# Final phase: regrouping of the shared-expert blocks, with five run during routing and three after the routed experts, and three engines' loops adapted

A Trainium2 kernel in raw Bass, reviewed for correctness before it was run.

## The reference

~~~python
import numpy as np
import jax
import jax.numpy as jnp
def _softmax(x, axis=-1):
    return jax.nn.softmax(x, axis=axis)
def _gelu(x):
    return jax.nn.gelu(x, approximate=True)
def _silu(x):
    return jax.nn.silu(x)
def _sigmoid(x):
    return jax.nn.sigmoid(x)
def _layernorm(x, axis=-1, eps=1e-05):
    m = jnp.mean(x, axis=axis, keepdims=True)
    v = jnp.var(x, axis=axis, keepdims=True)
    return (x - m) / jnp.sqrt(v + eps)
def _scatter_add(tgt, idx, src, axis=0):
    return tgt.at[idx].add(src)
def _segment_sum(src, seg, n):
    return jax.ops.segment_sum(src, seg, n)
kernel_name = 'mk_flamingo_gated_d2_seqx_r4_841d1a'
def setup_inputs(seed: int=0):
    np.random.seed(seed)
    _w = jnp.asarray
    def _rec_inputs():
        import jax
        import jax.numpy as jnp
        _rk = jax.random.key(seed)
        x = -0.0002928 + 1 * jax.random.normal(jax.random.fold_in(_rk, 1), (16, 256, 256), jnp.float32)
        _lenS = 256 - jax.random.randint(jax.random.fold_in(_rk, 7), (16,), 0, max(1, 256 // 4) + 1, jnp.int32)
        _lenS2 = 77 - jax.random.randint(jax.random.fold_in(_rk, 8), (16,), 0, max(1, 77 // 4) + 1, jnp.int32)
        _ctx_1024P = jax.random.normal(jax.random.fold_in(_rk, 11), (16, 16, 256), jnp.float32)
        _ctx_1024c = jax.random.dirichlet(jax.random.fold_in(_rk, 511), 0.3 * jnp.ones((16,), jnp.float32), (16, 77))
        _ctx_1024t = jnp.einsum('bsk,bkd->bsd', _ctx_1024c, _ctx_1024P)
        _ctx_1024t = _ctx_1024t * jax.lax.rsqrt(jnp.mean(jnp.square(_ctx_1024t)) + 1e-12) * 0.953939
        ctx_1024 = -1.39393e-06 + 0.999914 * (_ctx_1024t + 0.3 * jax.random.normal(jax.random.fold_in(_rk, 611), (16, 77, 256), jnp.float32))
        _g = jax.random.normal(jax.random.fold_in(_rk, 9001), (2, 2), jnp.float32)
        _g = jnp.sign(_g) * jnp.maximum(jnp.abs(_g), 1.0) + (_g == 0) * 1.0
        g_xattn = _g[0]
        g_ffn = _g[1]
        return (x, ctx_1024, g_xattn, g_ffn)
    x, ctx_1024, g_xattn, g_ffn = _rec_inputs()
    def _L0_xattn_setup():
        import jax, jax.numpy as jnp
        import numpy as np
        import math
        NUM_HEADS = 16
        key = jax.random.key(seed)
        ks = jax.random.split(key, 9)
        B, S, D = (2, 512, 256)
        hd = D // NUM_HEADS
        s_in = 1.0 / math.sqrt(D)
        return {'q': jax.random.normal(ks[0], (B, S, D), jnp.float32), 'k': jax.random.normal(ks[1], (B, S, D), jnp.float32), 'v': jax.random.normal(ks[2], (B, S, D), jnp.float32), 'Wq': jax.random.normal(ks[3], (D, D), jnp.float32) * s_in, 'bq': jnp.zeros((D,), jnp.float32), 'Wk': jax.random.normal(ks[4], (D, hd), jnp.float32) * s_in, 'bk': jnp.zeros((hd,), jnp.float32), 'Wv': jax.random.normal(ks[5], (D, hd), jnp.float32) * s_in, 'bv': jnp.zeros((hd,), jnp.float32)}
    _L0_xattn_all = _L0_xattn_setup()
    _L0_xattn_in = {k: v for k, v in _L0_xattn_all.items() if k in ('Wq', 'bq', 'Wk', 'bk', 'Wv', 'bv')}
    del _L0_xattn_all
    def _L0_ffn_setup():
        import jax, jax.numpy as jnp
        import numpy as np
        LN_EPS = 1e-05
        NORM_EPS = 1e-12
        def _layernorm(x, gamma, beta):
            mu = x.mean(axis=-1, keepdims=True)
            var = ((x - mu) ** 2).mean(axis=-1, keepdims=True)
            return (x - mu) * jax.lax.rsqrt(var + LN_EPS) * gamma + beta
        def _l2norm(x, axis):
            n = jnp.sqrt((x ** 2).sum(axis=axis, keepdims=True))
            return x / jnp.maximum(n, NORM_EPS)
        key = jax.random.key(seed)
        ks = jax.random.split(key, 4)
        B, N, D, E, S, H = (64, 64, 256, 16, 16, 64)
        x = jax.random.normal(ks[0], (B, N, D), dtype=jnp.float32)
        mu = jax.random.normal(ks[1], (D, E, S), dtype=jnp.float32) / np.sqrt(D)
        w1 = jax.random.normal(ks[2], (E, D, H), dtype=jnp.float32) * np.sqrt(2.0 / D)
        w2 = jax.random.normal(ks[3], (E, H, D), dtype=jnp.float32) * np.sqrt(2.0 / (H + D))
        return {'x': x, 'ln_gamma': jnp.ones((D,), jnp.float32), 'ln_beta': jnp.zeros((D,), jnp.float32), 'mu': mu, 'scale': jnp.ones((1,), jnp.float32), 'w1': w1, 'b1': jnp.zeros((E, H), jnp.float32), 'w2': w2, 'b2': jnp.zeros((E, D), jnp.float32)}
    _L0_ffn_all = _L0_ffn_setup()
    _L0_ffn_in = {k: v for k, v in _L0_ffn_all.items() if k in ('ln_gamma', 'ln_beta', 'mu', 'scale', 'w1', 'b1', 'w2', 'b2')}
    del _L0_ffn_all
    def _L1_xattn_setup():
        import jax, jax.numpy as jnp
        import numpy as np
        B, S, D, DFF = (4, 512, 256, 1024)
        EPS = 1e-05
        def layernorm(x, gamma, beta):
            mu = jnp.mean(x, axis=-1, keepdims=True)
            var = jnp.var(x, axis=-1, keepdims=True)
            return (x - mu) * jax.lax.rsqrt(var + EPS) * gamma + beta
        def attention(Q, K, V, causal):
            d_k = Q.shape[-1]
            scores = jnp.einsum('bqd,bkd->bqk', Q, K) / jnp.sqrt(jnp.asarray(d_k, Q.dtype))
            if causal:
                q_len, k_len = (scores.shape[-2], scores.shape[-1])
                mask = jnp.tril(jnp.ones((q_len, k_len), dtype=bool))
                scores = jnp.where(mask[None], scores, jnp.asarray(-jnp.inf, scores.dtype))
            w = jax.nn.softmax(scores, axis=-1)
            return jnp.einsum('bqk,bkd->bqd', w, V)
        key = jax.random.key(seed)
        ks = jax.random.split(key, 12)
        sd = 0.02
        return {'y': jax.random.normal(ks[0], (B, S, D), jnp.float32), 'Z': jax.random.normal(ks[1], (B, S, D), jnp.float32), 'w1': jax.random.normal(ks[2], (D, DFF), jnp.float32) * sd, 'b1': jnp.zeros((DFF,), jnp.float32), 'w2': jax.random.normal(ks[3], (DFF, D), jnp.float32) * sd, 'b2': jnp.zeros((D,), jnp.float32), 'g1': jnp.ones((D,), jnp.float32), 'beta1': jnp.zeros((D,), jnp.float32), 'g2': jnp.ones((D,), jnp.float32), 'beta2': jnp.zeros((D,), jnp.float32), 'g3': jnp.ones((D,), jnp.float32), 'beta3': jnp.zeros((D,), jnp.float32)}
    _L1_xattn_all = _L1_xattn_setup()
    _L1_xattn_in = {k: v for k, v in _L1_xattn_all.items() if k in ('w1', 'b1', 'w2', 'b2', 'g1', 'beta1', 'g2', 'beta2', 'g3', 'beta3')}
    del _L1_xattn_all
    def _L1_ffn_setup():
        import jax, jax.numpy as jnp
        import numpy as np
        D = 256
        H = 192
        E = 8
        K = 2
        NS = 2
        ROUTE_SCALE = 1.0
        def _gated_mlp(x, w1, w2):
            h = x @ w1.T
            y, g = jnp.split(h, 2, axis=-1)
            return y * jax.nn.silu(g) @ w2.T
        key = jax.random.key(seed)
        ks = jax.random.split(key, 6)
        s = 0.02
        return {'x': jax.random.normal(ks[0], (2, 256, D), jnp.float32), 'gate_w': jax.random.normal(ks[1], (E, D), jnp.float32) * s, 'W1': jax.random.normal(ks[2], (E, 2 * H, D), jnp.float32) * s, 'W2': jax.random.normal(ks[3], (E, D, H), jnp.float32) * s, 'Ws1': jax.random.normal(ks[4], (2 * NS * H, D), jnp.float32) * s, 'Ws2': jax.random.normal(ks[5], (D, NS * H), jnp.float32) * s}
    _L1_ffn_all = _L1_ffn_setup()
    _L1_ffn_in = {k: v for k, v in _L1_ffn_all.items() if k in ('gate_w', 'W1', 'W2', 'Ws1', 'Ws2')}
    del _L1_ffn_all
    return {'x': x, 'ctx_1024': ctx_1024, 'g_xattn': g_xattn, 'g_ffn': g_ffn, 'L0_xattn_Wq': _L0_xattn_in['Wq'], 'L0_xattn_bq': _L0_xattn_in['bq'], 'L0_xattn_Wk': _L0_xattn_in['Wk'], 'L0_xattn_bk': _L0_xattn_in['bk'], 'L0_xattn_Wv': _L0_xattn_in['Wv'], 'L0_xattn_bv': _L0_xattn_in['bv'], 'L0_ffn_ln_gamma': _L0_ffn_in['ln_gamma'], 'L0_ffn_ln_beta': _L0_ffn_in['ln_beta'], 'L0_ffn_mu': _L0_ffn_in['mu'], 'L0_ffn_scale': _L0_ffn_in['scale'], 'L0_ffn_w1': _L0_ffn_in['w1'], 'L0_ffn_b1': _L0_ffn_in['b1'], 'L0_ffn_w2': _L0_ffn_in['w2'], 'L0_ffn_b2': _L0_ffn_in['b2'], 'L1_xattn_w1': _L1_xattn_in['w1'], 'L1_xattn_b1': _L1_xattn_in['b1'], 'L1_xattn_w2': _L1_xattn_in['w2'], 'L1_xattn_b2': _L1_xattn_in['b2'], 'L1_xattn_g1': _L1_xattn_in['g1'], 'L1_xattn_beta1': _L1_xattn_in['beta1'], 'L1_xattn_g2': _L1_xattn_in['g2'], 'L1_xattn_beta2': _L1_xattn_in['beta2'], 'L1_xattn_g3': _L1_xattn_in['g3'], 'L1_xattn_beta3': _L1_xattn_in['beta3'], 'L1_ffn_gate_w': _L1_ffn_in['gate_w'], 'L1_ffn_W1': _L1_ffn_in['W1'], 'L1_ffn_W2': _L1_ffn_in['W2'], 'L1_ffn_Ws1': _L1_ffn_in['Ws1'], 'L1_ffn_Ws2': _L1_ffn_in['Ws2']}
def reference(x, ctx_1024, g_xattn, g_ffn, L0_xattn_Wq, L0_xattn_bq, L0_xattn_Wk, L0_xattn_bk, L0_xattn_Wv, L0_xattn_bv, L0_ffn_ln_gamma, L0_ffn_ln_beta, L0_ffn_mu, L0_ffn_scale, L0_ffn_w1, L0_ffn_b1, L0_ffn_w2, L0_ffn_b2, L1_xattn_w1, L1_xattn_b1, L1_xattn_w2, L1_xattn_b2, L1_xattn_g1, L1_xattn_beta1, L1_xattn_g2, L1_xattn_beta2, L1_xattn_g3, L1_xattn_beta3, L1_ffn_gate_w, L1_ffn_W1, L1_ffn_W2, L1_ffn_Ws1, L1_ffn_Ws2):
    import jax
    import jax.numpy as jnp
    def _L0_xattn_ref(q, k, v, Wq, bq, Wk, bk, Wv, bv):
        import jax, jax.numpy as jnp
        import numpy as np
        import math
        NUM_HEADS = 16
        B, S, D = q.shape
        H = NUM_HEADS
        hd = D // H
        qp = (q @ Wq + bq).reshape(B, H, S, hd)
        kp = k @ Wk + bk
        vp = v @ Wv + bv
        scale = 1.0 / math.sqrt(D)
        att = jnp.einsum('bhsd,btd->bhst', qp, kp) * scale
        att = jax.nn.softmax(att, axis=-1)
        out = jnp.einsum('bhst,btd->bhsd', att, vp)
        out = out.transpose(0, 2, 1, 3).reshape(B, S, D)
        return out
    def _L0_ffn_ref(x, ln_gamma, ln_beta, mu, scale, w1, b1, w2, b2):
        import jax, jax.numpy as jnp
        import numpy as np
        LN_EPS = 1e-05
        NORM_EPS = 1e-12
        def _layernorm(x, gamma, beta):
            mu = x.mean(axis=-1, keepdims=True)
            var = ((x - mu) ** 2).mean(axis=-1, keepdims=True)
            return (x - mu) * jax.lax.rsqrt(var + LN_EPS) * gamma + beta
        def _l2norm(x, axis):
            n = jnp.sqrt((x ** 2).sum(axis=axis, keepdims=True))
            return x / jnp.maximum(n, NORM_EPS)
        B, N, D = x.shape
        _, E, S = mu.shape
        xn = _layernorm(x, ln_gamma, ln_beta)
        x_unit = _l2norm(xn, axis=-1)
        mu_unit = _l2norm(mu, axis=0)
        logits = jnp.einsum('bnd,des->bnes', x_unit * scale, mu_unit)
        dispatch = jax.nn.softmax(logits, axis=1)
        combine = jax.nn.softmax(logits.reshape(B, N, E * S), axis=-1).reshape(B, N, E, S)
        slot_in = jnp.einsum('bnd,bnes->besd', xn, dispatch)
        h = jax.nn.gelu(jnp.einsum('besd,edh->besh', slot_in, w1) + b1[None, :, None, :], approximate=False)
        slot_out = jnp.einsum('besh,ehd->besd', h, w2) + b2[None, :, None, :]
        out = jnp.einsum('besd,bnes->bnd', slot_out, combine)
        return out
    def _L1_xattn_ref(y, Z, w1, b1, w2, b2, g1, beta1, g2, beta2, g3, beta3):
        import jax, jax.numpy as jnp
        import numpy as np
        B, S, D, DFF = (4, 512, 256, 1024)
        EPS = 1e-05
        def layernorm(x, gamma, beta):
            mu = jnp.mean(x, axis=-1, keepdims=True)
            var = jnp.var(x, axis=-1, keepdims=True)
            return (x - mu) * jax.lax.rsqrt(var + EPS) * gamma + beta
        def attention(Q, K, V, causal):
            d_k = Q.shape[-1]
            scores = jnp.einsum('bqd,bkd->bqk', Q, K) / jnp.sqrt(jnp.asarray(d_k, Q.dtype))
            if causal:
                q_len, k_len = (scores.shape[-2], scores.shape[-1])
                mask = jnp.tril(jnp.ones((q_len, k_len), dtype=bool))
                scores = jnp.where(mask[None], scores, jnp.asarray(-jnp.inf, scores.dtype))
            w = jax.nn.softmax(scores, axis=-1)
            return jnp.einsum('bqk,bkd->bqd', w, V)
        sa = attention(y, y, y, causal=True)
        y = layernorm(y + sa, g1, beta1)
        ca = attention(y, Z, Z, causal=False)
        y = layernorm(y + ca, g2, beta2)
        h = jax.nn.relu(jnp.einsum('bsd,df->bsf', y, w1) + b1)
        ff = jnp.einsum('bsf,fd->bsd', h, w2) + b2
        y = layernorm(y + ff, g3, beta3)
        return y
    def _L1_ffn_ref(x, gate_w, W1, W2, Ws1, Ws2):
        import jax, jax.numpy as jnp
        import numpy as np
        D = 256
        H = 192
        E = 8
        K = 2
        NS = 2
        ROUTE_SCALE = 1.0
        def _gated_mlp(x, w1, w2):
            h = x @ w1.T
            y, g = jnp.split(h, 2, axis=-1)
            return y * jax.nn.silu(g) @ w2.T
        x_shape = x.shape
        xf = x.reshape(-1, D)
        T = xf.shape[0]
        scores = jax.nn.softmax((xf @ gate_w.T).astype(jnp.float32), axis=-1)
        top_vals, top_idx = jax.lax.top_k(scores, K)
        weights = (top_vals * ROUTE_SCALE).astype(x.dtype)
        w_dense = jnp.zeros((T, E), x.dtype).at[jnp.arange(T)[:, None], top_idx].set(weights)
        h = jnp.einsum('td,ehd->teh', xf, W1)
        y, g = jnp.split(h, 2, axis=-1)
        eo = jnp.einsum('teh,edh->ted', y * jax.nn.silu(g), W2)
        z = jnp.einsum('te,ted->td', w_dense, eo)
        z = z + _gated_mlp(xf, Ws1, Ws2)
        return z.reshape(x_shape)
    x = x + jnp.tanh(g_xattn[0]) * _L0_xattn_ref(_layernorm(x, axis=-1), ctx_1024, ctx_1024, L0_xattn_Wq, L0_xattn_bq, L0_xattn_Wk, L0_xattn_bk, L0_xattn_Wv, L0_xattn_bv)
    x = x + jnp.tanh(g_ffn[0]) * _L0_ffn_ref(_layernorm(x, axis=-1), L0_ffn_ln_gamma, L0_ffn_ln_beta, L0_ffn_mu, L0_ffn_scale, L0_ffn_w1, L0_ffn_b1, L0_ffn_w2, L0_ffn_b2)
    x = x + jnp.tanh(g_xattn[1]) * _L1_xattn_ref(_layernorm(x, axis=-1), ctx_1024, L1_xattn_w1, L1_xattn_b1, L1_xattn_w2, L1_xattn_b2, L1_xattn_g1, L1_xattn_beta1, L1_xattn_g2, L1_xattn_beta2, L1_xattn_g3, L1_xattn_beta3)
    x = x + jnp.tanh(g_ffn[1]) * _L1_ffn_ref(_layernorm(x, axis=-1), L1_ffn_gate_w, L1_ffn_W1, L1_ffn_W2, L1_ffn_Ws1, L1_ffn_Ws2)
    return x
_drawn_inputs = setup_inputs
def setup_inputs(seed=0):
    import zlib
    import numpy as np
    out = dict(_drawn_inputs(seed))
    spreads = {'g_ffn': (-1.0, 0.6),
     'L0_xattn_bq': (0.0, 0.8),
     'L0_xattn_bk': (0.0, 2.0),
     'L0_xattn_bv': (0.0, 0.1),
     'L0_ffn_ln_gamma': (1.0, 0.6),
     'L0_ffn_ln_beta': (0.0, 0.8),
     'L0_ffn_b1': (0.0, 0.8),
     'L0_ffn_b2': (0.0, 0.655),
     'L1_xattn_b1': (0.0, 0.1),
     'L1_xattn_b2': (0.0, 0.1),
     'L1_xattn_g1': (1.0, 0.2),
     'L1_xattn_beta1': (0.0, 0.1),
     'L1_xattn_g2': (1.0, 0.2),
     'L1_xattn_beta2': (0.0, 0.1),
     'L1_xattn_g3': (1.0, 0.2),
     'L1_xattn_beta3': (0.0, 0.1)}
    factors = {'L0_ffn_mu': 45.222,
     'L1_ffn_gate_w': 8.0,
     'L1_ffn_W1': 8.0,
     'L1_ffn_W2': 8.0,
     'L1_ffn_Ws1': 8.0,
     'L1_ffn_Ws2': 8.0}
    for name, (base, spread) in spreads.items():
        noise = np.random.default_rng([zlib.crc32(name.encode()), seed]).standard_normal(out[name].shape)
        drawn = base * np.exp(spread * noise) if base else spread * noise
        out[name] = jnp.asarray(drawn.astype(out[name].dtype))
    for name, factor in factors.items():
        out[name] = (out[name] * factor).astype(out[name].dtype)
    return out
~~~

## The kernel before

This version passed the check below.

Parts that the change does not touch are left out, as marked.

~~~python
from contextlib import ExitStack
import concourse.bass as bass
from concourse import mybir
F32 = mybir.dt.float32
F32R = mybir.dt.float32r
F16 = mybir.dt.float16
BF16 = mybir.dt.bfloat16
U32 = mybir.dt.uint32
ALU = mybir.AluOpType
ACT = mybir.ActivationFunctionType
AX = mybir.AxisListType
P = 128
NB, S, D = 16, 256, 256
TT = S // P
KD = D // P
L = 77
G, HD = 16, 16
UG = 8
NE0, NS0, H0 = 16, 16, 64
SLOTS = NE0 * NS0
FF = 1024
FC = FF // P
NE1, H1 = 8, 192
SH = 384
SC = SH // P
CW = 2 * D + D
XW = 2 * 2 * H1 + 2 * D
TB = 512
NBLK = NB * S // TB
BT = TB // P
NT = NB * S // P
TOKENS = NB * S
XT = 2 * NT + NE1 - 1
ROW = D + 2
ROWS = NE1 * TOKENS + 14 * P
FILL = ROWS // P // (NB - 1)
LN_EPS = 1e-5
# ... lines 38 to 82 left out
class Kernel:
# ... lines 84 to 86 left out
    def sb(self, ctx, name, shape, dt=F32):
        return ctx.enter_context(self.nc.sbuf_tensor(name, shape, dt))
    def ps(self, ctx, name, shape, dt=F32):
        return ctx.enter_context(self.nc.psum_tensor(name, shape, dt))
    def sig(self, ctx, name, per=1, step=1):
        sem = ctx.enter_context(self.nc.semaphore(name))
# ... lines 93 to 103 left out
    def build(self):
        nc = self.nc
        self.sorted_rows = nc.dram_tensor("sorted_rows", [ROWS, ROW], F32, kind="Internal").ap()
        self.expert_out = nc.dram_tensor("expert_out", [2 * TOKENS, D], F32, kind="Internal").ap()
# ... lines 108 to 144 left out
    def phase_a(self, c):
# ... lines 146 to 246 left out
        PRE, MID, OUT, MIX = range(4)
# ... lines 248 to 268 left out
        def _(sp):
            def load_x(b):
                sp.dma_start(at(X, b), ins["x"].rearrange("b (t p) d -> p b t d", p=P)[:, b] if isinstance(b, int)
                             else at(ins["x"].rearrange("b (t p) d -> p b t d", p=P), b)).then_inc(x_in.sem, 16)
            def load_ctx(b):
                reuse(sp, kv_mm, b)
# ... lines 275 to 375 left out
        def _(act):
# ... lines 377 to 429 left out
            def xuT_out(b):
                need(act, xut_mm, b)
                reuse(act, lt_mm, b)
                act.copy(xuT[:].rearrange("p k s -> p (k s)"), psR[:]).then_inc(xut_ev.sem, 1)
            def combine(b):
                need(act, nm_done, b, 1)
                reuse(act, ct_mm, b)
# ... lines 437 to 590 left out
        def _(pe):
# ... lines 592 to 651 left out
            def values(b, w):
# ... lines 653 to 661 left out
                W = 3 * (HD + 1)
# ... lines 663 to 703 left out
    def phase_b(self, c):
# ... lines 705 to 738 left out
        def _(act):
            for e in range(NE0):
# ... lines 741 to 745 left out
                if e < 2:
                    act.wait_ge(zero_done.sem, 1)
                else:
                    act.wait_ge(o_mm.sem, e - 1)
                act.wait_ge(h_mm.sem, e + 1)
# ... lines 751 to 788 left out
    def phase_c(self, c):
        nc, ins = self.nc, self.ins
        X, CT, SL, ident = self.X, self.CT, self.SL, self.ident
        sb = lambda n, s, d=F32: self.sb(c, n, s, d)
        sig = lambda n, per=1, step=1: self.sig(c, n, per, step)
        ISQ = float(D) ** -0.5
        YW = D + 2
# ... lines 796 to 806 left out
        E = sb("sa_exp", [P, 3, P])
# ... lines 808 to 818 left out
        for n in ("l3", "la", "lb", "lc"):
            lns[n] = dict(bs=sb(f"bs_{n}", [P, TT, 6]), mv=sb(f"mv_{n}", [P, TT, 2]), rs=sb(f"rs_{n}", [P, TT]),
                          xg=sb(f"xg_{n}", [P, TT, D]) if n != "l3" else None,
                          st=sig(f"st_{n}"), mvd=sig(f"mvd_{n}"), rss=sig(f"rss_{n}", 2), xgd=sig(f"xgd_{n}"),
                          done=sig(f"done_{n}"))
# ... lines 824 to 842 left out
        SELF, CROSS, MLP, LAST = range(4)
        order = [(SELF, "slot_outputs"), (MLP, "mlp_in", 0), (SELF, "so_out"), (CROSS, "y1_center"), (SELF, "mix"),
                 (CROSS, "y1_scale"), (LAST, "residual3"), (CROSS, "turn_y1"), (MLP, "hidden_out", 0),
                 (CROSS, "y1T_out"), (LAST, "stats_c"), (MLP, "mlp_in", 1), (CROSS, "ca_scores"), (SELF, "x2"),
                 (MLP, "hidden_hi", 0), (LAST, "mean_c"), (LAST, "rstd_c"), (MLP, "hidden_lo", 0), (CROSS, "ca_max"),
                 (CROSS, "ca_bias"), (MLP, "hidden_out", 1), (MLP, "mlp_out", 0), (CROSS, "ca_exps"),
                 (SELF, "stats_3"), (CROSS, "turn_pc"), (MLP, "mlp_in", 2), (SELF, "mean_3"), (LAST, "y3_center"),
                 (CROSS, "sums2"), (MLP, "hidden_hi", 1), (SELF, "rstd3"), (CROSS, "pcT_out"), (SELF, "shift3"),
                 (CROSS, "ca_out"), (MLP, "y2_bias"), (MLP, "hidden_out", 2), (SELF, "y0"), (MLP, "hidden_lo", 1),
                 (LAST, "y3_scale"), (MLP, "mlp_out", 1), (SELF, "turn_y"), (CROSS, "residual2"), (SELF, "yT_out"),
                 (MLP, "hidden_hi", 2), (CROSS, "stats_b"), (MLP, "mlp_in", 3), (CROSS, "mean_b"),
                 (CROSS, "y2_center"), (MLP, "hidden_lo", 2), (CROSS, "rstd_b"), (CROSS, "y2_scale"),
                 (MLP, "hidden_out", 3), (SELF, "sa_scores"), (MLP, "mlp_out", 2), (CROSS, "turn_y2"),
                 (SELF, "sa_exps"), (SELF, "mask"), (MLP, "hidden_hi", 3), (CROSS, "y2_hi"), (SELF, "sa_out"),
                 (LAST, "x3"), (MLP, "hidden_lo", 3), (CROSS, "y2_lo"), (SELF, "sums1"), (MLP, "mlp_out", 3),
                 (SELF, "residual1"), (SELF, "stats_a"), (SELF, "mean_a"), (SELF, "rstd_a")]
        block = c.enter_context(nc.Block())
        @block.sync
        def _(sp):
            def load(b):
# ... lines 863 to 865 left out
                if isinstance(b, int):
                    src = SL[:, :, b, :]
                else:
                    src = SL[:, :, bass.ds(b, 1), :].rearrange("p k a s -> p k (a s)")
                sp.dma_start(slT[:], src).then_inc(load_in.sem, 16)
# ... lines 871 to 881 left out
            load_ctx(NB - 1)
            for n in range(SC):
                sp.dma_start(self.stage_shared(n), ins["shared_chunks"][:, n]).then_inc(chunk_in.sem, 16)
            sp.dma_start(self.stage_expert(0), ins["expert_chunks"][:, 0]).then_inc(chunk_in.sem, 16)
            sp.wait_ge(chunk_in.sem, 16 * (SC + 1))
        @block.gpsimd
        def _(pool):
# ... lines 889 to 915 left out
            def hidden_hi(b, q):
                need(pool, h_ev, b, q + 1)
                if q < 2:
                    reuse(pool, f2_mm, b, q + 3)
                else:
                    need(pool, f2_mm, b, q - 1)
                alone(pool)
# ... lines 923 to 926 left out
        def _(act):
# ... lines 928 to 971 left out
            def hidden_out(b, q):
                need(act, h_mm, b, q + 1)
                if q < 2:
                    reuse(act, hl_done, b, q + 3)
                else:
                    need(act, hl_done, b, q - 1)
                for j in range(2):
# ... lines 979 to 1125 left out
        def _(pe):
            def mm(out, lhsT, rhs, start=True, stop=True):
                return pe.matmul(out, lhsT, rhs, start=start, stop=stop)
            def mm3(out, lh, ll, rh, rl, start, stop, shared=False):
                pe.matmul(out, lh, rh, start=start, stop=False, skip_group_check=shared)
                pe.matmul(out, lh, rl, start=False, stop=False, skip_group_check=shared)
                return pe.matmul(out, ll, rh, start=False, stop=stop, skip_group_check=shared)
            def turn4(dst, src):
                for k in range(2):
                    for t in range(2):
                        last = pe.transpose(dst[:, k * S + t * P:k * S + (t + 1) * P], src[:, t, k * P:(k + 1) * P], ident[:])
                return last
            def slot_outputs(b):
                if not isinstance(b, int):
                    need(pe, load_in, b)
                reuse(pe, r1_done, b)
                turn4(psT, SL[:, :, b, :] if isinstance(b, int) else slT).then_inc(so_mm.sem, 1)
            def mix(b):
                need(pe, so_ev, b)
                reuse(pe, r1_done, b)
                weights = CT[:, b] if isinstance(b, int) else combT
                for t in range(TT):
                    for k in range(TT):
# ... lines 1149 to 1179 left out
            def turn_pc(b):
                need(pe, ca_exp, b)
                for t in range(TT):
                    last = pe.transpose(psT2[0:L, t * P:(t + 1) * P], pc[:, t, :], ident[:])
                last.then_inc(pct_mm.sem, 1)
            def ca_out(b):
# ... lines 1186 to 1192 left out
            def mlp_in(b, q):
                if q == 0:
                    need(pe, y2l_ev, b)
                if q < 2:
                    reuse(pe, h_ev, b, q + 3)
                else:
                    need(pe, h_ev, b, q - 1)
                for j in range(2):
# ... lines 1201 to 1219 left out
    def phase_d(self, c):
        nc, ins, ident = self.nc, self.ins, self.ident
        sb = lambda n, s, d=F32: self.sb(c, n, s, d)
        sig = lambda n, per=1, step=1: self.sig(c, n, per, step)
        X = self.X[:].rearrange("p (j a) t d -> p j (a t) d", j=NBLK)
        Y = self.out.rearrange("(j a) (t p) d -> p j (a t) d", p=P, j=NBLK)
        sorted_rows, expert_out = self.sorted_rows, self.expert_out
        early = self.early
        sh, sl = sb("s_weights_hi", [P, SC, CW], F32R), sb("s_weights_lo", [P, SC, CW], F32R)
        eh, el = sb("x_weights_hi", [P, NE1, XW], F32R), sb("x_weights_lo", [P, NE1, XW], F32R)
        router = sb("router", [P, KD, P])
# ... lines 1231 to 1233 left out
        beforeb, onesb = sb("before", [P, P], BF16), sb("ones_b", [P, P], BF16)
        zn = sb("m_z", [P, 3, BT, ROW])
        zf = sb("m_zT", [P, KD, TB])
        zh, zl = sb("m_zT_hi", [P, 2, KD, TB], F32R), sb("m_zT_lo", [P, 2, KD, TB], F32R)
# ... lines 1238 to 1264 left out
        xH = psU
        xY = psA[:].rearrange("p (s a) d -> p s a d", s=2)
        xZ = (psT[:, 0:KD * P].rearrange("p (k q) -> p k q", q=P), psR[:, 0:KD, :])
        filled, made = sig("m_filled"), sig("m_made")
        gate_in, stage_in = sig("m_router_in", 1, 16), [sig(f"m_stage_in{j}", 1, 16) for j in range(2)]
        wsh_done, wsl_done, weh_done, wel_done = sig("m_wsh"), sig("m_wsl"), sig("m_weh"), sig("m_wel")
        st, mvd, rss, zn_done = sig("m_st"), sig("m_mvd"), sig("m_rss"), sig("m_zn")
        zt_mm, zf_ev, zh_done, zl_done, r_mm = sig("m_zt_mm"), sig("m_zf"), sig("m_zh"), sig("m_zl"), sig("m_r_mm")
        top_done, idx_done, pick_done, hits_done = sig("m_top"), sig("m_idx"), sig("m_pick"), sig("m_hits")
        tag_done, rank_mm, place_done, slot_done = sig("m_tag"), sig("m_rank_mm"), sig("m_place"), sig("m_slot")
        sent = [sig(f"m_sent{j}", 1, 16) for j in range(3)]
        up_mm, silu_ev, mul_done, hh_done, hl_done, dn_mm, res_done = (sig(f"m_{n}") for n in ("up_mm", "silu", "mul", "hh", "hl", "dn_mm", "res"))
        t_step = sig("m_table_step")
        table, gate_exp, gate_w = sig("m_table"), sig("m_gate_exp"), sig("m_gate_w")
        xz_in = [sig(f"x_z_in{j}", 1, 16) for j in range(BT)]
        aim_f_done, aim_done = sig("x_aim_f"), sig("x_aim")
        xt_mm, xh_done, xl_done, xu_mm, xs_ev, xm_done = (sig(f"x_{n}") for n in ("zt_mm", "zh", "zl", "up_mm", "silu", "mul"))
        xht_mm, xhh_done, xhl_done, xd_mm, xo_ev = (sig(f"x_{n}") for n in ("ht_mm", "hh", "hl", "dn_mm", "out_ev"))
        xo_out = [sig(f"x_sent{j}", 1, 16) for j in range(3)]
        back_in = [[sig(f"m_back_in{i}{j}", 1, 16) for j in range(2)] for i in range(2)]
        sum_done, o_out = sig("m_sum", 2), sig("m_o_out", 1, 16)
        FIRST, LAST = [0, 1, 3, 4, 6, 7], [2, 5]
        TURN = FIRST + LAST
        BESIDE = len(FIRST) * SC
        def units(s):
            return [u for u in range(2 * s - 1, 2 * s + 1) if u >= 0] if s < NBLK else list(range(2 * NBLK - 1, BESIDE))
        kept = expert_out.rearrange("(i j p t) d -> p i j (t d)", i=2, j=NBLK, p=P)
        block = c.enter_context(nc.Block())
        @block.sync
        def _(sp):
            sp.wait_ge(filled.sem, 1)
            sp.dma_start(router[:, :, 0:NE1], ins["gate_wT"].rearrange("(k p) e -> p k e", p=P)).then_inc(gate_in.sem, 16)
            for e in range(1, NE1):
                if e == 1:
                    sp.wait_ge(wsl_done.sem, SC)
                else:
                    sp.wait_ge(wel_done.sem, e - 1)
                sp.dma_start(self.stage_expert(e), ins["expert_chunks"][:, e]).then_inc(stage_in[e % 2].sem, 16)
            for j in range(3):
                sp.wait_ge(sent[j].sem, 16 * 2 * BT * len(range(j, NBLK, 3)))
            sp.wait_ge(table.sem, 3)
            for i in range(XT):
                r = sp.value_load(row_i[0:1, i:i + 1], min_val=0, max_val=ROWS - P)
                if i >= BT:
                    sp.wait_ge(xt_mm.sem, i - BT + 1)
                    sp.wait_ge(aim_f_done.sem, i - BT + 1)
                sp.dma_start(zn[:, 0, i % BT, :], sorted_rows[bass.ds(r, P), :]).then_inc(xz_in[i % BT].sem, 16)
            sp.wait_ge(wel_done.sem, NE1)
            for j in range(3):
# ... lines 1314 to 1325 left out
        def _(pool):
# ... lines 1327 to 1352 left out
            for s in range(NBLK):
                pool.wait_ge(slot_done.sem, s + 1)
                pool.wait_ge(tag_done.sem, s + 1)
                for i in range(2):
                    for t in range(BT):
                        pool.indirect_dma_start(out=sorted_rows[:, :], in_=zn[:, s % 3, t, :], in_offset=None,
                                                out_offset=bass.IndirectOffsetOnAxis(ap=slot_i[:, s % 2, i, t:t + 1], axis=0))\
                            .then_inc(sent[s % 3].sem, 16)
# ... lines 1361 to 1376 left out
        def _(act):
            def shared_hi(n):
                act.copy(sh[:, n, :], self.stage_shared(n)).then_inc(wsh_done.sem, 1)
            def expert_hi(e):
                if e >= 1:
                    act.wait_ge(stage_in[e % 2].sem, 16 * ((e + 1) // 2))
                act.copy(eh[:, e, :], self.stage_expert(e)).then_inc(weh_done.sem, 1)
            def apply(f, slot):
                act.wait_ge(rss.sem, 4 * (f // 2 + 1))
                for t in range(BT):
                    n = f * BT + t
                    last = act.activation(zn[:, slot, t, 0:D], X[:, f, t, :], ACT.Identity, bias=nmr[:, n:n + 1], scale=rs[:, n:n + 1])
                return last
            def rows_in(f):
                if f >= 3:
                    act.wait_ge(sent[f % 3].sem, 16 * 2 * BT * (f // 3))
                act.copy(zn[:, f % 3, :, D:D + 1], token[:, f * BT:(f + 1) * BT].rearrange("p (t a) -> p t a", a=1))
                apply(f, f % 3).then_inc(zn_done.sem, 1)
            def zf_out(f, k):
                act.wait_ge(zt_mm.sem, 2 * f + k + 1)
                if k == 0 and f >= 1:
                    act.wait_ge(r_mm.sem, f)
                    act.wait_ge(zl_done.sem, len([b for b in FIRST if b < f]))
                act.copy(zf[:, k, :], psT[:]).then_inc(zf_ev.sem, 1)
            def z_hi(b):
                act.wait_ge(zf_ev.sem, 2 * (b + 1))
                j = FIRST.index(b)
                if j >= 2:
                    act.wait_ge(up_mm.sem, (j - 1) * SC)
                act.copy(zh[:, j % 2], zf[:]).then_inc(zh_done.sem, 1)
            def silu(m):
                act.wait_ge(up_mm.sem, m + 1)
                if m >= 2:
                    act.wait_ge(mul_done.sem, m - 1)
                act.activation(sg[:, m % 2, :], psG[:, m % 2, :], ACT.Silu).then_inc(silu_ev.sem, 1)
            def hidden_hi(m):
                act.wait_ge(mul_done.sem, m + 1)
                if m >= 3:
                    act.wait_ge(dn_mm.sem, m - 2)
                act.copy(hh[:, m % 3, :], hf[:, m % 2, :]).then_inc(hh_done.sem, 1)
            act.wait_ge(made.sem, 2)
            rows_in(0)
            rows_in(1)
            for n in range(SC):
                shared_hi(n)
            zf_out(0, 0)
            zf_out(0, 1)
            z_hi(0)
            expert_hi(0)
            for s in range(NBLK + 1):
                first, *others = units(s)
                if s + 1 < NBLK:
                    zf_out(s + 1, 0)
                silu(first)
                if s + 1 < NBLK:
                    zf_out(s + 1, 1)
                    if s + 1 in FIRST:
                        z_hi(s + 1)
                hidden_hi(first)
                for m in others:
                    silu(m)
                    hidden_hi(m)
                if s + 2 < NBLK:
                    rows_in(s + 2)
                if s + 1 < NE1:
                    expert_hi(s + 1)
            act.wait_ge(sent[2].sem, 16 * 2 * BT * 2)
            apply(LAST[0], 2).then_inc(zn_done.sem, 1)
            act.wait_ge(table.sem, 3)
            act.activation(topd[:], topd[:], ACT.Exp).then_inc(gate_exp.sem, 1)
            def x_zhi(i):
# ... lines 1448 to 1462 left out
                act.wait_ge(xd_mm.sem, i + 1)
                if i >= 3:
                    act.wait_ge(xo_out[i % 3].sem, 16 * (i // 3))
                act.copy(xo[:, i % 3, :], xY[:, i % 2, 0, :]).then_inc(xo_ev.sem, 1)
            x_zhi(0)
            x_zhi(1)
            for i in range(XT + 2):
                if i == BT:
                    act.wait_ge(sent[1].sem, 16 * 2 * BT * 3)
                    apply(LAST[1], 1).then_inc(zn_done.sem, 1)
                if i < XT:
                    x_silu(i)
                if i + 2 < XT:
                    x_zhi(i + 2)
                if i >= 2:
                    x_out(i - 2)
                if 1 <= i <= XT:
                    x_hi(i - 1)
            def z_turned(q, k):
                j = len(FIRST) + q
                act.wait_ge(zt_mm.sem, 2 * NBLK + 2 * q + k + 1)
                act.copy(zh[:, j % 2, k, :], (psT[:], psR[:].rearrange("p t q -> p (t q)"))[k]).then_inc(zh_done.sem, 1)
            z_turned(0, 0)
            z_turned(0, 1)
            for m in range(BESIDE, NBLK * SC):
                silu(m)
                hidden_hi(m)
                if m == BESIDE:
                    z_turned(1, 0)
                    z_turned(1, 1)
        @block.vector
        def _(dve):
            def shared_lo(n):
                dve.wait_ge(wsh_done.sem, n + 1)
                dve.tensor_tensor(sl[:, n, :], self.stage_shared(n), sh[:, n, :].bitcast(F32), ALU.subtract).then_inc(wsl_done.sem, 1)
            def expert_lo(e):
                dve.wait_ge(weh_done.sem, e + 1)
                dve.tensor_tensor(el[:, e, :], self.stage_expert(e), eh[:, e, :].bitcast(F32), ALU.subtract).then_inc(wel_done.sem, 1)
            def stats(f):
                alone(dve)
                for t in range(BT):
                    last = dve.bn_stats(bs[:, f * BT + t, :], X[:, f, t, :])
                last.then_inc(st.sem, 1)
                dve.wait_ge(st.sem, f + 1)
                alone(dve)
                for t in range(BT):
                    last = dve.bn_aggr(mv[:, f * BT + t, :], bs[:, f * BT + t, :])
                last.then_inc(mvd.sem, 1)
            def top_two(f):
                tile = lambda t: top[:, f * BT + t, :]
                dve.wait_ge(r_mm.sem, f + 1)
# ... lines 1514 to 1531 left out
                if f >= 3:
                    dve.wait_ge(sent[f % 3].sem, 16 * 2 * BT * (f // 3))
                dve.tensor_copy(zn[:, f % 3, :, D + 1:D + 2], idxf[:, :, 0:1]).then_inc(tag_done.sem, 1)
            def places(f):
                ranks = psT[:, 0:(BT + 1) * NE1].rearrange("p (t e) -> p t e", e=NE1)
                dve.wait_ge(rank_mm.sem, f + 1)
                dve.tensor_tensor(place[:], ranks[:, 0:BT, :], spread(base[:].rearrange("p (a e) -> p a e", a=1), 1, BT), ALU.add)\
                   .then_inc(place_done.sem, 1)
                dve.wait_ge(place_done.sem, 4 * f + 1)
                dve.tensor_tensor(base[:], ranks[:, BT, :], base[:], ALU.add).then_inc(place_done.sem, 1)
                dve.tensor_tensor(picked[:], pick[:], spread(place[:].rearrange("p (a t) e -> p a t e", a=1), 1, 2), ALU.mult)\
                   .then_inc(place_done.sem, 1)
# ... lines 1544 to 1549 left out
            def z_lo(b):
                j = FIRST.index(b)
                dve.wait_ge(zh_done.sem, j + 1)
                dve.tensor_tensor(zl[:, j % 2], zf[:], zh[:, j % 2].bitcast(F32), ALU.subtract).then_inc(zl_done.sem, 1)
# ... lines 1554 to 1558 left out
            def hidden_lo(m):
                dve.wait_ge(hh_done.sem, m + 1)
                dve.tensor_tensor(hl[:, m % 3, :], hf[:, m % 2, :], hh[:, m % 3, :].bitcast(F32), ALU.subtract).then_inc(hl_done.sem, 1)
                if m % SC == 0 and m not in (0, BESIDE):
                    result(m // SC - 1)
            def result(j):
                b = TURN[j]
                dve.wait_ge(dn_mm.sem, (j + 1) * SC)
                for h in range(2):
                    part = slice(2 * h, 2 * h + 2)
# ... lines 1569 to 1600 left out
                dve.tensor_tensor(row_f[:], row_f[:], tile_f[:], ALU.add).then_inc(t_step.sem, 1)
                dve.wait_ge(t_step.sem, 12)
                dve.tensor_scalar(row_i[:], row_f[:], float(P), None, ALU.mult).then_inc(table.sem, 1)
                dve.tensor_scalar(owner_i[:], owner[:], float(NE1 - 1), None, ALU.min).then_inc(table.sem, 1)
                dve.tensor_tensor(topd[:], top[:], spread(top[:, :, 0:1], 2, 8), ALU.subtract).then_inc(table.sem, 1)
            dve.wait_ge(filled.sem, 2)
            dve.tensor_copy(beforeb[:], before)
            dve.tensor_copy(experts[:], experts_i)
            dve.tensor_copy(rung[:], rung_i)
            dve.tensor_copy(tile_f[:], tile_i)
            dve.tensor_copy(token[:], token_i).then_inc(made.sem, 1)
            dve.wait_ge(made.sem, 1)
            dve.tensor_scalar(token[:], token[:], 1.0 / TOKENS, None, ALU.mult)
            dve.tensor_scalar(base[:], experts[:], float(TOKENS), None, ALU.mult).then_inc(made.sem, 1)
            dve.wait_ge(made.sem, 2)
            for f in range(4):
                stats(f)
            for n in range(SC):
                shared_lo(n)
            z_lo(0)
            expert_lo(0)
            for s in range(NBLK + 1):
                first, *others = units(s)
                if s < NBLK:
                    top_two(s)
                hidden(first)
                hidden_lo(first)
                if s < NBLK:
                    places(s)
                if s + 1 in FIRST:
                    z_lo(s + 1)
                if s in (0, 2):
                    stats(s + 4)
                    stats(s + 5)
                if s == NBLK - 1:
                    tile_table()
                for m in others:
                    hidden(m)
                    hidden_lo(m)
                if s + 1 < NE1:
                    expert_lo(s + 1)
            result(len(FIRST) - 1)
            def aims(i):
                dve.wait_ge(xz_in[i % BT].sem, 16 * (i // BT + 1))
                if i >= 6:
                    dve.wait_ge(aim_done.sem, i - 5)
                dve.scalar_tensor_tensor(out=aim[:, i % 6:i % 6 + 1], in0=zn[:, 0, i % BT, D + 1:D + 2], scalar=owner[:, i:i + 1],
                                         in1=zn[:, 0, i % BT, D:D + 1], op0=ALU.not_equal, op1=ALU.add).then_inc(aim_f_done.sem, 1)
                dve.wait_ge(aim_f_done.sem, i + 1)
                if i >= 6:
# ... lines 1651 to 1689 left out
            dve.wait_ge(gate_w.sem, 3)
            def z_lo_turned(q):
                j = len(FIRST) + q
                for k, turned in enumerate((psT[:], psR[:].rearrange("p t q -> p (t q)"))):
                    dve.wait_ge(zh_done.sem, len(FIRST) + 2 * q + k + 1)
                    last = dve.tensor_tensor(zl[:, j % 2, k, :], turned, zh[:, j % 2, k, :].bitcast(F32), ALU.subtract)
                last.then_inc(zl_done.sem, 1)
            def combine(c_):
                b = TURN[c_]
                for i in range(2):
                    dve.wait_ge(back_in[i][c_ % 2].sem, 16 * (c_ // 2 + 1))
                    if i == 1:
                        dve.wait_ge(sum_done.sem, 2 * c_ + 1)
                    for t in range(BT):
                        n = b * BT + t
                        last = dve.scalar_tensor_tensor(out=X[:, b, t, :], in0=back[:, c_ % 2, i, t * D:(t + 1) * D], scalar=gw[:, n, i:i + 1],
                                                        in1=X[:, b, t, :], op0=ALU.mult, op1=ALU.add)
                    last.then_inc(sum_done.sem, 1)
            z_lo_turned(0)
            for m in range(BESIDE, NBLK * SC):
                hidden(m)
                hidden_lo(m)
                if m == BESIDE:
                    z_lo_turned(1)
                combine(m - BESIDE)
            result(NBLK - 1)
            combine(NBLK - 2)
            combine(NBLK - 1)
        @block.tensor
        def _(pe):
            pe.wait_ge(gate_in.sem, 16)
            pe.wait_ge(made.sem, 2)
            def turn_z(f, k):
                if k == 0:
                    pe.wait_ge(zn_done.sem, f + 1)
                if f or k:
                    pe.wait_ge(zf_ev.sem, 2 * f + k)
                if k == 0 and f >= 2:
                    pe.wait_ge(place_done.sem, 4 * (f - 1))
                for t in range(BT):
                    last = pe.transpose(psT[:, t * P:(t + 1) * P], zn[:, f % 3, t, k * P:(k + 1) * P], ident[:])
                last.then_inc(zt_mm.sem, 1)
            def logits(f):
                pe.wait_ge(zf_ev.sem, 2 * (f + 1))
                if f >= 1:
                    pe.wait_ge(idx_done.sem, 2 * f)
                for t in range(BT):
                    for k in range(KD):
                        last = pe.matmul(psR[:, t, :], zf[:, k, t * P:(t + 1) * P], router[:, k, :], start=(k == 0), stop=(k == KD - 1))
                last.then_inc(r_mm.sem, 1)
            def ranks(f):
                pe.wait_ge(hits_done.sem, f + 1)
                if f + 1 < NBLK:
# ... lines 1743 to 1749 left out
            def up(m):
                j, n = m // SC, m % SC
                pe.wait_ge(wsl_done.sem, n + 1)
                pe.wait_ge(zl_done.sem, j + 1)
                if m >= 2:
                    pe.wait_ge(mul_done.sem, m - 1)
                for ps_, col in ((psG, D), (psU, 0)):
                    for k in range(KD):
                        cols = slice(col + k * P, col + (k + 1) * P)
                        out = ps_[:, m % 2, :]
                        pe.matmul(out, sh[:, n, cols], zh[:, j % 2, k, :], start=(k == 0), stop=False)
                        pe.matmul(out, sh[:, n, cols], zl[:, j % 2, k, :], start=False, stop=False)
                        last = pe.matmul(out, sl[:, n, cols], zh[:, j % 2, k, :], start=False, stop=(k == KD - 1))
                last.then_inc(up_mm.sem, 1)
            def down(m):
                j, n = m // SC, m % SC
                pe.wait_ge(hl_done.sem, m + 1)
                if n == 0 and j >= 1:
                    pe.wait_ge(res_done.sem, j)
                for t in range(BT):
                    cols = slice(t * P, (t + 1) * P)
                    pe.matmul(psA[:, t, :], hh[:, m % 3, cols], sh[:, n, 2 * D:CW], start=(n == 0 and t % 2 == 0), stop=False, skip_group_check=True)
                    pe.matmul(psA[:, t, :], hh[:, m % 3, cols], sl[:, n, 2 * D:CW], start=False, stop=False, skip_group_check=True)
                    last = pe.matmul(psA[:, t, :], hl[:, m % 3, cols], sh[:, n, 2 * D:CW], start=False, stop=(n == SC - 1), skip_group_check=True)
                last.then_inc(dn_mm.sem, 1)
            turn_z(0, 0)
            turn_z(0, 1)
            logits(0)
            for s in range(NBLK + 1):
                first, *others = units(s)
                if s + 1 < NBLK:
                    turn_z(s + 1, 0)
                up(first)
                if s + 1 < NBLK:
                    turn_z(s + 1, 1)
                if first:
                    down(first - 1)
                if s < NBLK:
                    ranks(s)
                for m in others:
                    up(m)
                    if m == others[0] and s + 1 < NBLK:
                        logits(s + 1)
                    down(m - 1)
                if not others:
                    logits(s + 1)
            down(BESIDE - 1)
            pe.wait_ge(table.sem, 3)
            pe.wait_ge(wel_done.sem, NE1)
            pe.wait_ge(res_done.sem, len(FIRST))
            pe.wait_ge(place_done.sem, 4 * NBLK)
            def x_turn(i):
                pe.wait_ge(xz_in[i % BT].sem, 16 * (i // BT + 1))
                if i >= 2:
                    pe.wait_ge(xl_done.sem, i - 1)
                for k in range(KD):
                    last = pe.transpose(xZ[i % 2][:, k, :], zn[:, 0, i % BT, k * P:(k + 1) * P], ident[:])
                last.then_inc(xt_mm.sem, 1)
            owners = {}
            def x_owner(i):
# ... lines 1810 to 1823 left out
            def x_hturn(i):
                pe.wait_ge(xm_done.sem, i + 1)
                if i >= 2:
                    pe.wait_ge(xhl_done.sem, i - 1)
                pe.transpose(xH[:, i % 2, 0:P], hf[:, i % 2, 0:P], ident[:])
                pe.transpose(xH[:, i % 2, P:2 * P], hf[:, i % 2, P:2 * P], ident[:]).then_inc(xht_mm.sem, 1)
            def x_down(i):
                e = owners[i]
# ... lines 1832 to 1843 left out
            x_turn(0)
            x_turn(1)
            for i in range(XT + 2):
                if i < XT:
                    x_up(i)
                if i + 1 < XT:
                    x_owner(i + 1)
                if i + 2 < XT:
                    x_turn(i + 2)
                if i >= 2:
                    x_down(i - 2)
                if 1 <= i <= XT:
                    x_hturn(i - 1)
            pe.wait_ge(xo_ev.sem, XT)
            def turn_last(q):
                pe.wait_ge(zn_done.sem, NBLK + q + 1)
                if q:
                    pe.wait_ge(zl_done.sem, len(FIRST) + q)
                for k in range(KD):
                    for t in range(BT):
                        out = psT[:, t * P:(t + 1) * P] if k == 0 else psR[:, t, :]
                        last = pe.transpose(out, zn[:, 2 - q, t, k * P:(k + 1) * P], ident[:])
                    last.then_inc(zt_mm.sem, 1)
            turn_last(0)
            for m in range(BESIDE, NBLK * SC):
                up(m)
                if m == BESIDE:
                    turn_last(1)
                else:
                    down(m - 1)
            down(NBLK * SC - 1)
def spread(ap, dim, n):
    shape = list(ap.shape)
    shape[dim] = n
    return ap.broadcast_to(shape)
def at2(tensor, b):
    if isinstance(b, int):
        return tensor[:, b, :]
    return tensor[:, bass.ds(b, 1), :].rearrange("p a n -> p (a n)")
def layout(inputs):
    import numpy as np
    d = {k: np.asarray(v) for k, v in inputs.items()}
    def columns(v):
        return v.reshape(-1, P).T
    d["wk8"] = np.tile(d.pop("L0_xattn_Wk"), (1, UG))
    d["bk8"] = np.tile(d.pop("L0_xattn_bk"), UG)
    d["bq_cols"] = columns(d.pop("L0_xattn_bq"))
    d["ctxT"] = d["ctx_1024"].transpose(0, 2, 1)
    d["w1_pairs"] = d.pop("L0_ffn_w1").transpose(1, 0, 2).reshape(D, NE0 * H0)
    d["b1_cols"] = columns(d.pop("L0_ffn_b1").reshape(-1))
    d["b2_cols"] = d.pop("L0_ffn_b2").T.reshape(KD, P, NE0).transpose(1, 0, 2)
    d["fb1_cols"] = columns(d.pop("L1_xattn_b1"))
    ws1, ws2 = d.pop("L1_ffn_Ws1").T.reshape(KD, P, 2, SC, P), d.pop("L1_ffn_Ws2").T.reshape(SC, P, D)
    by_chunk = lambda m: m.transpose(1, 2, 0, 3).reshape(P, SC, D)
    d["shared_chunks"] = np.concatenate([by_chunk(ws1[:, :, 0]), by_chunk(ws1[:, :, 1]), ws2.transpose(1, 0, 2)], axis=2)
    up = d.pop("L1_ffn_W1").transpose(2, 0, 1).reshape(KD, P, NE1, 2 * H1)
# ... lines 1900 to 1902 left out
    d["gate_wT"] = d.pop("L1_ffn_gate_w").T
    return {k: np.ascontiguousarray(v) for k, v in d.items()}
def kernel(**inputs):
    from concourse import bacc
# ... lines 1907 to 1909 left out
    ins = {name: nc.dram_tensor(name, a.shape, mybir.dt.from_np(a.dtype), kind="ExternalInput").ap()
           for name, a in arrays.items()}
    out = nc.dram_tensor("out", (NB, S, D), F32, kind="ExternalOutput").ap()
    Kernel(nc, ins, out).build()
    return run_bass_kernel_spmd(nc, [arrays], core_ids=[0]).results[0]["out"]
~~~

## The change

The change moves one more 512-token block's shared-expert work out of the routing loop and into the tail that runs after the routed experts. `FIRST` shrinks to five blocks and `LAST` grows to three, so the routing loop needs exactly `NBLK` trips and loses its special last trip. Block 7 is normalised again into `zn` slot 2 once that slot's first tail block has been transposed. It then goes through the same transpose, high/low split, up and down path, while the weighted sums of the routed results are spread over the nine tail units.

~~~diff
--- before.py
+++ after.py
@@ -1282,13 +1282,13 @@
         xht_mm, xhh_done, xhl_done, xd_mm, xo_ev = (sig(f"x_{n}") for n in ("ht_mm", "hh", "hl", "dn_mm", "out_ev"))
         xo_out = [sig(f"x_sent{j}", 1, 16) for j in range(3)]
         back_in = [[sig(f"m_back_in{i}{j}", 1, 16) for j in range(2)] for i in range(2)]
         sum_done, o_out = sig("m_sum", 2), sig("m_o_out", 1, 16)
-        FIRST, LAST = [0, 1, 3, 4, 6, 7], [2, 5]
+        FIRST, LAST = [0, 1, 3, 4, 6], [2, 5, 7]
         TURN = FIRST + LAST
         BESIDE = len(FIRST) * SC
         def units(s):
-            return [u for u in range(2 * s - 1, 2 * s + 1) if u >= 0] if s < NBLK else list(range(2 * NBLK - 1, BESIDE))
+            return [u for u in range(2 * s - 1, 2 * s + 1) if u >= 0]
         kept = expert_out.rearrange("(i j p t) d -> p i j (t d)", i=2, j=NBLK, p=P)
         block = c.enter_context(nc.Block())
         @block.sync
         def _(sp):
@@ -1422,9 +1422,9 @@
             zf_out(0, 0)
             zf_out(0, 1)
             z_hi(0)
             expert_hi(0)
-            for s in range(NBLK + 1):
+            for s in range(NBLK):
                 first, *others = units(s)
                 if s + 1 < NBLK:
                     zf_out(s + 1, 0)
                 silu(first)
@@ -1480,17 +1480,20 @@
                     x_hi(i - 1)
             def z_turned(q, k):
                 j = len(FIRST) + q
                 act.wait_ge(zt_mm.sem, 2 * NBLK + 2 * q + k + 1)
+                if q == 2:
+                    act.wait_ge(up_mm.sem, (j - 1) * SC)
                 act.copy(zh[:, j % 2, k, :], (psT[:], psR[:].rearrange("p t q -> p (t q)"))[k]).then_inc(zh_done.sem, 1)
             z_turned(0, 0)
             z_turned(0, 1)
+            apply(LAST[2], 2).then_inc(zn_done.sem, 1)
             for m in range(BESIDE, NBLK * SC):
                 silu(m)
                 hidden_hi(m)
-                if m == BESIDE:
-                    z_turned(1, 0)
-                    z_turned(1, 1)
+                if m in (BESIDE, BESIDE + SC):
+                    z_turned(1 + (m - BESIDE) // SC, 0)
+                    z_turned(1 + (m - BESIDE) // SC, 1)
         @block.vector
         def _(dve):
             def shared_lo(n):
                 dve.wait_ge(wsh_done.sem, n + 1)
@@ -1618,16 +1621,14 @@
             for n in range(SC):
                 shared_lo(n)
             z_lo(0)
             expert_lo(0)
-            for s in range(NBLK + 1):
+            for s in range(NBLK):
                 first, *others = units(s)
-                if s < NBLK:
-                    top_two(s)
+                top_two(s)
                 hidden(first)
                 hidden_lo(first)
-                if s < NBLK:
-                    places(s)
+                places(s)
                 if s + 1 in FIRST:
                     z_lo(s + 1)
                 if s in (0, 2):
                     stats(s + 4)
@@ -1708,13 +1709,13 @@
             z_lo_turned(0)
             for m in range(BESIDE, NBLK * SC):
                 hidden(m)
                 hidden_lo(m)
-                if m == BESIDE:
-                    z_lo_turned(1)
-                combine(m - BESIDE)
+                if m in (BESIDE, BESIDE + SC):
+                    z_lo_turned(1 + (m - BESIDE) // SC)
+                if m - BESIDE < NBLK - 1:
+                    combine(m - BESIDE)
             result(NBLK - 1)
-            combine(NBLK - 2)
             combine(NBLK - 1)
         @block.tensor
         def _(pe):
             pe.wait_ge(gate_in.sem, 16)
@@ -1774,19 +1775,18 @@
                 last.then_inc(dn_mm.sem, 1)
             turn_z(0, 0)
             turn_z(0, 1)
             logits(0)
-            for s in range(NBLK + 1):
+            for s in range(NBLK):
                 first, *others = units(s)
                 if s + 1 < NBLK:
                     turn_z(s + 1, 0)
                 up(first)
                 if s + 1 < NBLK:
                     turn_z(s + 1, 1)
                 if first:
                     down(first - 1)
-                if s < NBLK:
-                    ranks(s)
+                ranks(s)
                 for m in others:
                     up(m)
                     if m == others[0] and s + 1 < NBLK:
                         logits(s + 1)
@@ -1861,16 +1861,16 @@
                     pe.wait_ge(zl_done.sem, len(FIRST) + q)
                 for k in range(KD):
                     for t in range(BT):
                         out = psT[:, t * P:(t + 1) * P] if k == 0 else psR[:, t, :]
-                        last = pe.transpose(out, zn[:, 2 - q, t, k * P:(k + 1) * P], ident[:])
+                        last = pe.transpose(out, zn[:, 2 - q % 2, t, k * P:(k + 1) * P], ident[:])
                     last.then_inc(zt_mm.sem, 1)
             turn_last(0)
             for m in range(BESIDE, NBLK * SC):
                 up(m)
-                if m == BESIDE:
-                    turn_last(1)
-                else:
+                if m in (BESIDE, BESIDE + SC):
+                    turn_last(1 + (m - BESIDE) // SC)
+                if m > BESIDE:
                     down(m - 1)
             down(NBLK * SC - 1)
 def spread(ap, dim, n):
     shape = list(ap.shape)
~~~

## The check

The check is the build for the chip, then a run in the instruction-level simulator with its race detector on. The run must end, and the outputs must be finite and agree with the reference within bounds. The ways it can end:

A. it passes
B. a data race: two accesses to the same memory (SBUF, PSUM or DRAM) that nothing orders, a PSUM bank conflict among them
C. a semaphore race: a wait that different increments can meet, or an increment or clear that is not ordered with a wait and can change what the wait sees
D. deadlock or hang: instructions wait on each other for ever, whether the build finds the cycle, the simulator stops, or the run times out
E. NaN or inf turns up in an output or on the way
F. wrong values: finite, but they differ from the reference by more than the check allows
G. a read of memory that was never written or still holds another tile's data, or an access out of bounds
H. the build refuses the kernel: no space, an operand or instruction that the hardware rules do not allow, or a check of the builder such as low-precision accumulation
I. the chip stops the program with an error

## The review, before the run

Constants: NBLK=8, SC=3, BT=4. `BESIDE` is now 15 and `TURN` is [0,1,3,4,6,2,5,7]. `units(s)` for s=0..7 gives [0], [1,2], …, [13,14], which is exactly 0..14, so dropping trip 8 loses no unit. `expert_hi` and `expert_lo` still reach expert 7 at s=6. `logits(s+1)` is still issued for blocks 1 to 7.

**Safe: `zn` slot 2.** `apply(LAST[2], 2)` follows `z_turned(0, 1)`, which waits for `zt_mm` 18, so `turn_last(0)` has finished reading the slot. The scatters from slot 2 were covered by the earlier `sent[2]` wait of 256. `zn_done` reaches 8+3=11, and `turn_last(2)` waits for 11. Its slot index `2 - q % 2` gives 2, 1, 2.

**Safe: `zh`/`zl`.** The tail blocks are j=5, 6, 7, in slots 1, 0, 1. `z_turned(2)` waits for `up_mm` 18, so units 15 to 17 have finished with slot 1. `zh_done` runs 5, then 7, 9, 11, and `z_lo_turned` waits for 5+2q+k+1. `zl_done` reaches 8, which `up(21)` needs.

**Safe: psT and psR.** `turn_last(q)` waits for `zl_done` 5+q. That comes after both the ACT copies and the DVE subtractions of the previous tail block.

**Safe: psA.** `down(15)`, `down(18)` and `down(21)` wait for `res_done` 5, 6 and 7. `result(4)` is called explicitly, `result(5)` at m=18 and `result(6)` at m=21.

**No deadlock found.** At m=18 PE issues `up(18)`, `turn_last(2)`, `down(17)`. `turn_last(2)` needs `zl_done` 7, which DVE gave at m=15. `result(5)` needs `dn_mm` 18, which `down(17)` gives. ACT's `z_turned(2)` needs `zt_mm` 21 and 22, which PE has already issued.

**Safe: ACT's read of `X[:, 7]`.** Only `result(7)` and `combine(7)` change that block, and both lie downstream of the apply.

**Least trusted: `result` against `combine` on DVE.** Both update the same block of `X` in place. `combine` waits for `back_in`, and for `sum_done` only between its two halves; it never waits for `res_done`. The old order kept the two apart:

- At m=21, `result(6)` (block 2) was followed by `combine(3)` on block 4.
- After the loop came `result(7)`, `combine(6)`, `combine(7)`. The wait `dve.wait_ge(sum_done.sem, 2 * c_ + 1)` inside `combine(6)` came after `result(7)` in queue order, so it also proved that `result(7)` had landed.

Now at m=21, `hidden_lo(21)` calls `result(6)`, which writes `X[:, 5]`. `m - BESIDE` is 6, so `combine(6)` follows at once and reads the same `X[:, 5]`, since TURN[6]=5. Only the `back_in[0][0]` wait lies between. That load fills a two-slot buffer, so reusing its slot depends on `combine(4)`, which ran at m=19, and not on `result(6)`.

The tail repeats the pattern. `result(NBLK - 1)` writes `X[:, 7]`, and `combine(NBLK - 1)` reads it next, because `combine(6)` no longer stands between them.

The Trainium skill's VectorE page says that the pipeline drain does not make a read after a write on the same engine safe without a semaphore. The kernel follows that rule elsewhere: `st` before `bn_aggr`, `aim_f_done`, `place_done`, `t_step`, and `sum_done` inside `combine` for this very tensor. A race detector should report the first `scalar_tensor_tensor` of `combine(6)` against `result(6)`.

The rest of `result` and the SP loads are not shown. A self-wait at the end of `result` would close the gap, but nothing visible suggests one. `down` consumes `res_done` on PE only.

**Numerics.** In program order the arithmetic is unchanged apart from the order of blocks, so finite and correct values are likely if the race does not bite.

Chances: A 13%, B 79%, C 2%, D 3%, E 0.5%, F 1%, G 1%, H 0.4%, I 0.1%.

Forecast: B

## The result

The version failed with a data race.

~~~text
RaceCondition: Single-core race (core 0)
READ(x_all) without proper synchronization with prior op WRITE(x_all) which is DVE instruction #2261, but this READ is only synchronized with DVE instructions through #2259.
Prior Instruction I-9227 : DVE TensorScalarPtr wait:S[m_dn_mm]>=21 out=[dt.float32@x_all_set+5120:[[8192, 128], [1, 512]]] in=[dt.float32@m_acc_set:[[1024, 128], [1, 512]], dt.float32@gates_set+3:[[4, 128], [1, 1]], dt.float32@x_all_set+5120:[[8192, 128], [1, 512]]] op0=AluOpType.mult reverse0=False op1=AluOpType.add reverse1=False apply_transpose=False is_tensor_scalar_addr=False is_scalar_tensor_tensor=True is_tensor_tensor_scan=False negate_second_output=False 
Current Instruction I-9230 : DVE TensorScalarPtr wait:S[m_back_in00]>=64 out=[dt.float32@x_all_set+5120:[[8192, 128], [1, 256]]] in=[dt.float32@early_weights_set:[[4096, 128], [1, 256]], dt.float32@top_gated_set+40:[[64, 128], [1, 1]], dt.float32@x_all_set+5120:[[8192, 128], [1, 256]]] op0=AluOpType.mult reverse0=False op1=AluOpType.add reverse1=False apply_transpose=False is_tensor_scalar_addr=False is_scalar_tensor_tensor=True is_tensor_tensor_scan=False negate_second_output=False 
~~~

## The repair

A later version passed the same check. Against the failing version:

~~~diff
--- before.py
+++ after.py
@@ -1691,18 +1691,20 @@
             dve.wait_ge(gate_w.sem, 3)
             def z_lo_turned(q):
                 j = len(FIRST) + q
                 for k, turned in enumerate((psT[:], psR[:].rearrange("p t q -> p (t q)"))):
                     dve.wait_ge(zh_done.sem, len(FIRST) + 2 * q + k + 1)
                     last = dve.tensor_tensor(zl[:, j % 2, k, :], turned, zh[:, j % 2, k, :].bitcast(F32), ALU.subtract)
                 last.then_inc(zl_done.sem, 1)
             def combine(c_):
                 b = TURN[c_]
+                if c_ >= len(FIRST):
+                    dve.wait_ge(res_done.sem, c_ + 1)
                 for i in range(2):
                     dve.wait_ge(back_in[i][c_ % 2].sem, 16 * (c_ // 2 + 1))
                     if i == 1:
                         dve.wait_ge(sum_done.sem, 2 * c_ + 1)
                     for t in range(BT):
                         n = b * BT + t
                         last = dve.scalar_tensor_tensor(out=X[:, b, t, :], in0=back[:, c_ % 2, i, t * D:(t + 1) * D], scalar=gw[:, n, i:i + 1],
                                                         in1=X[:, b, t, :], op0=ALU.mult, op1=ALU.add)
                     last.then_inc(sum_done.sem, 1)
~~~

## Why

The fault lies between two functions on the vector engine that both update `X` in place. `result(j)` adds the shared-expert sum to block `TURN[j]`. `combine(c_)` adds the routed sum to block `TURN[c_]`. Before the repair, `combine` waited only for `back_in`, and for `sum_done` between its two halves. Nothing in it waited for `result`.

The change made the two meet. With `FIRST` of five blocks, `BESIDE` is 15 and `TURN` is [0,1,3,4,6,2,5,7]. The tail loop runs m from 15 to 23. At m = 21, `hidden_lo(21)` calls `result(m // SC - 1)`, which is `result(6)`. Then `if m - BESIDE < NBLK - 1:` holds with 6 < 7, and `combine(6)` follows. Both work on block `TURN[6]` = 5.

The message fits this trip:

- The prior write waits for `m_dn_mm` >= 21, and `result(6)` waits for (6 + 1) * 3 = 21.
- The current read waits for `m_back_in00` >= 64, and `combine(6)` with i = 0 waits for 16 * (6 // 2 + 1) = 64.
- The offset 5120 in `x_all` is 5 * 1024, where block 5 starts. The offset 40 in `top_gated` is 2 * 20, and n is 5 * 4 + 0 = 20.

So the read is tile 0 of the first half of `combine(6)`. The write is the first 512-column update of `result(6)`. The detector knows completion only through #2259, and the write is #2261. The visible lines place `hidden_lo(21)`'s subtraction just before the result, and its wait on `hh_done` proves only that the product behind it had finished. That fits #2260 and #2259, but `hidden` is left out, so the naming of these two is an inference.

In the earlier version `result(6)` at m = 21 was followed by `combine(3)`, on block 4. `result(7)` on block 5 was followed by `combine(6)` on block 2 before `combine(7)`. The `sum_done` wait between the halves of the intervening `combine` also proved that the older result had finished. The change removed those intervening waits.

The repair is two lines: `if c_ >= len(FIRST):` and `dve.wait_ge(res_done.sem, c_ + 1)`. For c_ = 6 the wait is for 7, which the seventh `result` supplies. This removes the reported race. It is a real order, because the read now starts only after `result` has signalled its completion, so it does more than silence the check. It cannot wait for ever on its own account, since each `result` stands earlier in the same queue than the `combine` that waits for it. The passing run agrees.

For c_ = 7 the same lines cover the direct sequence `result(NBLK - 1)`, `combine(NBLK - 1)`. The message names one pair and does not show this one. By reading it has the same gap.

For c_ = 5 the wait looks unnecessary. `result(5)` runs at m = 18 and `combine(5)` at m = 20, with the `sum_done` waits of `combine(3)` and `combine(4)` between them.

The place of the `res_done` increment inside `result` is left out. The waits on the tensor engine imply one increment per call. The evidence does not settle whether any value came out wrong in the failing version.

## On a chip

The hazard is real in kind: the Trainium skill's page "VectorE: DVE Perf Modes" reports stale same-engine reads without a semaphore, and says that the pipeline drain does not prevent them. The same page found that one intervening vector instruction removed the staleness in its tests. `result` loops over two halves, so another instruction probably stands between this write and this read, and no run shown settles whether the chip would return wrong values here.

## The review in hindsight

The review was right, and it named the exact pair. The deciding step was to substitute numbers into the new loop: "`m - BESIDE` is 6, so `combine(6)` follows at once and reads the same `X[:, 5]`, since TURN[6]=5." It then asked what stood between the two and found only the `back_in[0][0]` wait, which the message prints as `m_back_in00` >= 64.

The comparison with the old order mattered as much. It saw that `combine(6)` had carried a `sum_done` wait that incidentally proved `result(7)` complete. It also said that `down` consumes `res_done` on the tensor engine only, which agrees with the printed lines, and that is the semaphore the repair waits on. It predicted the reported instruction pair.

One omission is small. The review cited the skill's rule on same-engine reads without that page's finding that one intervening instruction removed the staleness. That bears on harm on a chip and not on the forecast.

## What to carry to other kernels

When a change reorders or regroups work, list every pair of instructions on the vector engine that touch the same bytes, at least one of them writing, and find the wait or explicit drain that proves the first complete. In the version before the change, that proof was a wait belonging to an unrelated call which happened to stand between the two, and it vanished when the calls became neighbours. Put the trip numbers into both functions and check whether they now land on the same block back to back. Program order on the vector engine does not replace a semaphore wait.
